# A change to a kernel

A Trainium2 kernel in raw Bass. Each change is traced through the code before it is run; then its result is given, and at the end why.

## The inputs

The reference program's inputs, by name, type and shape:

~~~text
x: float32 [6250, 128]
src: int32 [200000]
dst: int32 [200000]
edge_weight: float32 [200000]
L0_gnn_weight: float32 [3, 128, 128]
L0_gnn_w_ih: float32 [384, 128]
L0_gnn_w_hh: float32 [384, 128]
L0_gnn_b_ih: float32 [384]
L0_gnn_b_hh: float32 [384]
L1_gnn_W0: float32 [128, 128]
L1_gnn_b0: float32 [128]
L1_gnn_W1: float32 [128, 128]
L1_gnn_b1: float32 [128]
L1_gnn_W2: float32 [128, 128]
L1_gnn_b2: float32 [128]
~~~

## The kernel

This version passes the check below. Parts that the changes do not touch are left out, as marked.

~~~python
from contextlib import ExitStack
import concourse.bass as bass
from concourse import mybir
# ... lines 4 to 9 stand in the diff
N_NODES = 6250
N_EDGES = 200000
N_LAYERS = 3
# ... lines 13 to 20 left out
TILES = -(-N_NODES // P)
NODES = TILES * P
# ... lines 23 to 25 left out
GW = NODES // GROUPS
# ... lines 27 to 29 left out
SLABS = 7
SH = TILES // SLABS
ROW = TILES * SUB
# ... lines 33 to 42 stand in the diff
STRIPS_PER_GATHER = WIN * LANES // SUB
BATCHES_PER_GATHER = STRIPS_PER_GATHER * STRIP_BATCHES
EB = 125
BLOCKS = N_EDGES // EB
# ... lines 47 to 53 stand in the diff
        def sb(name, shape, dt=F32):
            return ctx.enter_context(nc.sbuf_tensor(name, shape, dt))
        def sem(name):
            return ctx.enter_context(nc.semaphore(name))
        adj_w = nc.dram_tensor("adj_w", [SIZE + P], F32).ap()
        adj_c = nc.dram_tensor("adj_c", [SIZE + P], F32).ap()
        adj_h = nc.dram_tensor("adj_h", [SIZE], F16).ap()
        def strip_rows(adj):
            return adj[0:SIZE].rearrange("(u p e) -> u p e", p=P, e=ROW)
# ... lines 63 to 69 stand in the diff
            return shared[:, NODES + i * GW:NODES + (i + 1) * GW]
        Y = sb("Y", [P, TILES, P])
        ring = sb("ring", [P, SLABS, PARTS, SH, SUB])
        ident = sb("ident", [P, P])
# ... lines 74 to 88 left out
        x_tops = sb("x_tops", [P, GROUPS])
        x_top = sb("x_top", [P, 1])
        bound = sb("bound", [P, 1])
# ... lines 92 to 108 stand in the diff
        dst_r = sb("dst_r", [EB, EB], I32)
        w_r = sb("w_r", [EB, EB])
        same = sb("same", [EB, EB])
        both = sb("both", [EB, EB])
        junk = sb("junk", [EB, EB])
        earlier = sb("earlier", [EB, EB])
        thresholds = sb("thresholds", [EB, STRIPS - 1])
        tjunk = sb("tjunk", [EB, STRIPS - 1])
        row_id = sb("row_id", [EB, 1])
        w_sum = sb("w_sum", [EB, 1])
        count = sb("count", [EB, 1])
        n_before = sb("n_before", [EB, 1])
        lo_i = sb("lo_i", [EB, 1], I32)
# ... lines 122 to 125 left out
        ps = ctx.enter_context(nc.psum_tensor("ps", [P, 8, 512], F32))
        s_const = sem("s_const")
# ... lines 128 to 137 left out
        s_setp = sem("s_setp")
# ... lines 139 to 161 left out
        s_yh = sem("s_yh")
        s_mark = sem("s_mark")
        s_tops = sem("s_tops")
# ... lines 165 to 174 stand in the diff
        s_colv = sem("s_colv")
        s_hot = sem("s_hot")
        s_hotw = sem("s_hotw")
        s_bmm = sem("s_bmm")
        s_bev = sem("s_bev")
# ... lines 180 to 182 left out
        s_mark_dve = sem("s_mark_dve")
        s_mark_pool = sem("s_mark_pool")
        s_mark_pe = sem("s_mark_pe")
# ... lines 186 to 198 stand in the diff
        SET0 = 1
        SET_ALL = SET0 + NC + 3 + 1
        ring_flat = ring[:, :, :, :, :].rearrange("p s u h c -> p (s u h c)")
        def prep(i, dt=F32, width=GATHERS * SLOTS):
            v = ring_flat[0:LANES, i * GATHERS * SLOTS:i * GATHERS * SLOTS + width]
            return v if dt == F32 else v.bitcast(dt)
        def by_window(v, width=SLOTS):
            return v.rearrange("p (g e) -> p g e", e=width)
        strip_w = ring_flat[:, 0:2 * ROW].rearrange("p (b h c) -> p b h c", b=2, h=TILES)
# ... lines 208 to 215 stand in the diff
        Y_low = y_flat[:, NODES // 2:NODES].bitcast(F16).rearrange("p (t f) -> p t f", f=P)
        out_buf = ring_flat[:, 0:NODES].rearrange("p (t f) -> p t f", f=P)
        def group(t, g):
            return t[:, bass.ds(g * GW, GW)]
        def tile_cols(t, n=1):
            return slice(t * P, (t + n) * P)
# ... lines 222 to 227 stand in the diff
            sp.dma_start(w_raw[:, 0:3, :], w_ih.rearrange("(c p) f -> p c f", p=P)).then_inc(s_in, 16)
            sp.dma_start(w_raw[:, 3:6, :], w_hh.rearrange("(c p) f -> p c f", p=P)).then_inc(s_in, 16)
# ... lines 230 to 241 stand in the diff
                with sp.Fori(0, GATHERS) as t:
                    for b in range(STRIPS_PER_GATHER):
                        u = STRIPS_PER_GATHER * t + b
                        sp.wait_ge(s_bev, 2 * BUFS + 2 * STRIP_BATCHES * (u + 1))
                        for adj, strip in ((adj_w, strip_w), (adj_h, strip_h)):
                            sp.dma_start(strip_rows(adj)[bass.ds(u, 1), :, :].rearrange("o p e -> (o p) e"),
                                         strip[:, b, :, :].rearrange("p h c -> p (h c)"))\
                              .then_inc(s_strip[b], 16)
                        sp.wait_ge(s_strip[b], 32 * (t + 1))
                        sp.sem_inc(s_sfree, 1)
            with sp.Else():
                sp.wait_ge(s_zfill, 1)
# ... lines 254 to 257 left out
                with sp.Fori(0, BLOCKS) as b:
                    edges = bass.ds(b * EB, EB)
                    sp.wait_ge(s_bv, START + BV * b)
                    cols = [(src_c, src), (dst_c, dst)]
                    for k, (t, a) in enumerate(cols):
                        sp.dma_start(t[:, :], a[edges].rearrange("(p o) -> p o", o=1)).then_inc(s_ld[k], 16)
# ... lines 264 to 266 left out
                sp.wait_ge(s_scattered, START + BLOCKS)
            sp.sem_inc(s_built, 1)
            def stream(adj, dest, first):
                with sp.Fori(0, N_LAYERS) as l:
                    with sp.Fori(0, GROUPS) as g:
                        n = (first + l) * GROUPS + g
                        for s in range(SLABS):
                            sp.wait_ge(s_used, SLABS * n + s + 1)
# ... lines 275 to 282 left out
            for j, (c, n) in enumerate(CHUNKS):
                sp.wait_ge(s_outa, j + 1)
# ... lines 285 to 287 left out
                else:
                    sp.dma_start(out[FULL * P:N_NODES, :], out_buf[0:TAIL, FULL, :]).then_inc(s_out, 16)
            sp.wait_ge(s_out, 16 * NC)
        @block.gpsimd
        def _(pool):
            pool.memset(ident[:, :], 0.0).then_inc(s_const, 1)
            pool.memset(earlier[:, :], 1.0).then_inc(s_const, 1)
            pool.wait_ge(s_const, 2)
            pool.affine_select(out=ident[:, :], in_=ident[:, :], compare_op=ALU.not_equal, fill=1.0,
                               base=0, pattern=[[-1, P]], channel_multiplier=1).then_inc(s_const, 1)
            pool.affine_select(out=earlier[:, :], in_=earlier[:, :], compare_op=ALU.is_gt, fill=0.0,
                               base=0, pattern=[[-1, EB]], channel_multiplier=1).then_inc(s_const, 1)
            pool.iota(thresholds[:, :], pattern=[[SUB, STRIPS - 1]], base=SUB, channel_multiplier=0,
                      allow_small_or_imprecise_dtypes=True).then_inc(s_const, 1)
            pool.iota(row_id[:, :], pattern=[[0, 1]], base=0, channel_multiplier=1,
                      allow_small_or_imprecise_dtypes=True).then_inc(s_const, 1)
            pool.memset(eps_t[:, :], EPS).then_inc(s_const, 1)
            pool.memset(averager[:, :], 1.0 / P).then_inc(s_const, 1)
            pool.memset(x_tops[:, :], NORM_BOUND).then_inc(s_const, 1)
            pool.iota(bases[:, :], pattern=[[WIN * LANES, GATHERS]], base=0, channel_multiplier=WIN,
# ... lines 308 to 341 stand in the diff
                    pool.wait_ge(s_bv, START + BV * (b + 1))
                    pool.sem_inc(s_mark_pool, 1)
                    for adj, val, s in ((adj_w, w_sum, s_scw), (adj_c, count, s_scc)):
                        pool.indirect_dma_start(out=adj.rearrange("(e o) -> e o", o=1),
                                                out_offset=bass.IndirectOffsetOnAxis(ap=cell[:, 0:1], axis=0),
                                                in_=val[:, :], in_offset=None, compute_op=ALU.add).then_inc(s, 16)
                    pool.wait_ge(s_scw, 16 * (b + 1))
                    pool.wait_ge(s_scc, 16 * (b + 1))
                    pool.sem_inc(s_scattered, 1)
        @block.tensor
        def _(pe):
            pe.sem_inc(s_used, SLABS)
            pe.sem_inc(s_evac, FREE)
            pe.sem_inc(s_gate, FREE)
            for s in (s_gv, s_rz, s_n, s_ye, s_bv, s_scattered):
                pe.sem_inc(s, START)
            pe.sem_inc(s_bmm, BUFS)
            pe.sem_inc(s_bev, 2 * BUFS)
            pe.sem_inc(s_sfree, AHEAD)
            pe.sem_inc(s_cent, AHEAD)
            pe.sem_inc(s_std, AHEAD)
            pe.wait_ge(s_const, N_CONST)
            pe.wait_ge(s_in, 16 * N_IN)
            for j, (c, n) in enumerate(CHUNKS):
                if j >= 2:
                    pe.wait_ge(s_setv, SET0 + j - 1)
                for k in range(n):
                    mm = pe.transpose(ps[:, 6 + j % 2, k * P:(k + 1) * P], Y[:, c + k, :], ident[:, :])
                mm.then_inc(s_setp, 1)
            for j in range(9):
                mm = pe.transpose(ps[:, j // 4, (j % 4) * P:(j % 4 + 1) * P], w_raw[:, j, :], ident[:, :])
            mm.then_inc(s_setp, 1)
            pe.wait_ge(s_setv, SET_ALL)
            def node_major(layer, w):
                for j, (c, n) in enumerate(CHUNKS):
                    pe.wait_ge(s_ye, START + NC * layer + max(j - 1, 0))
                    for k in range(n):
                        mm = pe.matmul(ps[:, 6 + j % 2, k * P:(k + 1) * P], xT[:, tile_cols(c + k)], w,
                                       start=True, stop=True)
                    mm.then_inc(s_yp, 1)
                pe.wait_ge(s_ye, START + NC * layer + NC)
                pe.sem_inc(s_mark_pe, 1)
            def aggregate(n, bank, last=True):
                pe.wait_ge(s_evac, n + 1)
                for s in range(SLABS):
                    pe.wait_ge(s_slab[s], 16 * (n + 1))
                    for k in range(SH):
                        h = s * SH + k
                        mm = pe.matmul(ps[:, bank, 0:GW], Y[:, h, :], ring[:, s, :, k, :],
                                       start=(h == 0), stop=(last and h == TILES - 1))
                    mm.then_inc(s_used, 1)
            def gates(n, par, g):
                xg = xT[:, bass.ds(g * GW, GW)]
# ... lines 395 to 397 left out
                for bank, c in ((2, 0), (3, 1)):
                    pe.matmul(ps[:, bank, 0:GW], wT[:, c, :], aggS[par], start=True, stop=False)
# ... lines 400 to 433 stand in the diff
                n0 = l * GROUPS
                pe.wait_ge(s_gv, START + GV * n0)
                node_major(l, gw[:, bass.ds(l, 1), :].rearrange("p o f -> p (o f)"))
# ... lines 437 to 465 left out
            with pe.If(fits):
                with pe.Fori(0, N_LAYERS) as l:
# ... lines 468 to 473 left out
                    pe.transpose(ps[:, 3, 0:P], w_row[:, :], ident[:, :]).then_inc(s_bnd, 1)
                    pe.wait_ge(s_sc, SC * l + 9)
                    for j, (c, n) in enumerate(CHUNKS):
                        pe.wait_ge(s_ye, START + NC * layer + max(j - 3, 0))
                        for k in range(n):
                            mm = pe.matmul(ps[:, 4 + j % 4, k * P:(k + 1) * P], xT[:, tile_cols(c + k)], wcur[:, :],
                                           start=True, stop=True)
                        mm.then_inc(s_yp, 1)
                    pe.wait_ge(s_ye, START + NC * layer + NC)
                    pe.sem_inc(s_mark_pe, 1)
                    with pe.Fori(0, GROUPS // 2) as i:
                        for par in range(2):
                            n = n0 + 2 * i + par
                            pe.wait_ge(s_evac, n + 1)
                            for s in range(SLABS):
                                pe.wait_ge(s_slab[s], 16 * (n + 1))
                                for k in range(SH):
                                    for part in (Y_high, Y_low):
                                        mm = pe.matmul(ps[:, par, 0:GW], part[:, s * SH + k, :], ring_h[:, s, :, k, :],
                                                       start=(s == 0 and k == 0 and part is Y_high), stop=False)
                                mm.then_inc(s_used, 1)
# ... lines 495 to 510 left out
            for j, (c, n) in enumerate(CHUNKS):
# ... lines 512 to 514 left out
                for k in range(n):
                    mm = pe.transpose(ps[:, 4 + j % 4, k * P:(k + 1) * P], xT[:, tile_cols(c + k)], ident[:, :])
                mm.then_inc(s_outp, 1)
        @block.scalar
        def _(act):
# ... lines 520 to 523 left out
            for k, b in enumerate((b0, b1, b2)):
                act.dma_start(bg[:, k:k + 1], b.rearrange("(p o) -> p o", o=1)).then_inc(s_in, 16)
            def evac(n, par):
                act.wait_ge(s_used, SLABS * (n + 2))
                act.wait_ge(s_gate, n + 1)
                act.activation(aggS[par], ps[:, par, 0:GW], ACT.Copy).then_inc(s_evac, 1)
# ... lines 530 to 534 left out
                act.wait_ge(s_gv, START + GV * n + 2)
                act.activation(n_t, t_t, ACT.Tanh).then_inc(s_n, 1)
# ... lines 537 to 557 stand in the diff
                evac(n0, 0)
                with act.Fori(0, GROUPS // 2 - 1) as i:
# ... lines 560 to 567 left out
            def layer_norm(which):
                with act.Fori(0, GROUPS) as g:
                    act.wait_ge(s_cent, AHEAD + which * GROUPS + g + 1)
                    act.activation(group(y_flat, g), group(xT, g), ACT.Square).then_inc(s_sq, 1)
# ... lines 572 to 578 left out
            with act.Fori(0, GROUPS) as g:
                act.wait_ge(s_norm, g + 1)
                act.activation(group(resT, g), group(xT, g), ACT.Copy).then_inc(s_res, 1)
            with act.If(fits):
                with act.Fori(0, N_LAYERS) as l:
                    for j, (c, n) in enumerate(CHUNKS):
                        act.wait_ge(s_yp, NC * (N_LAYERS + l) + j + 1)
# ... lines 586 to 604 left out
            for j, (c, n) in enumerate(CHUNKS):
                act.wait_ge(s_outp, j + 1)
                act.activation(out_buf[:, c:c + n, :],
                               ps[:, 4 + j % 4, 0:n * P].rearrange("p (t f) -> p t f", f=P), ACT.Copy)\
                   .then_inc(s_outa, 1)
        @block.vector
        def _(dve):
            dve.memset(Y[:, FULL, :], 0.0).then_inc(s_setv, 1)
            for j, (c, n) in enumerate(CHUNKS):
                dve.wait_ge(s_setp, j + 1)
                dve.tensor_copy(xT[:, tile_cols(c, n)], ps[:, 6 + j % 2, 0:n * P]).then_inc(s_setv, 1)
            dve.wait_ge(s_setp, NC + 1)
            for j in range(3):
                n = min(4, 9 - 4 * j)
                dve.tensor_copy(wT[:, 4 * j:4 * j + n, :], ps[:, j, 0:n * P].rearrange("p (c f) -> p c f", f=P))\
                   .then_inc(s_setv, 1)
# ... lines 621 to 688 stand in the diff
                    for s in s_ld:
                        dve.wait_ge(s, 16 * (b + 1))
                    dve.wait_ge(s_scattered, START + b)
                    done = [0]
                    def step(ins):
                        done[0] += 1
                        ins.then_inc(s_bv, 1)
                        if done[0] < BV:
                            dve.wait_ge(s_bv, START + BV * b + done[0])
                    strip, major, minor, col, rep, keep, m1, m2 = (scal[:, i:i + 1] for i in range(8))
                    step(dve.tensor_scalar(same[:, :], src_r[:, :], src_c[:, 0:1], None, ALU.is_equal))
                    step(dve.scalar_tensor_tensor(out=both[:, :], in0=dst_r[:, :], scalar=dst_c[:, 0:1], in1=same[:, :],
                                                  op0=ALU.is_equal, op1=ALU.mult))
# ... lines 702 to 707 left out
                    step(dve.tensor_scalar(tjunk[:, :], thresholds[:, :], m1, 0.0, ALU.is_le, ALU.add,
                                           accum_out=strip))
# ... lines 710 to 723 left out
                    dve.sem_inc(s_mark_dve, 1)
# ... lines 725 to 729 left out
            def take_node_major(layer):
                for j, (c, n) in enumerate(CHUNKS):
                    dve.wait_ge(s_yp, NC * layer + j + 1)
                    dve.tensor_copy(Y[:, c:c + n, :], ps[:, 6 + j % 2, 0:n * P].rearrange("p (c f) -> p c f", f=P))\
                       .then_inc(s_ye, 1)
            with dve.Fori(0, N_LAYERS) as l:
                take_node_major(l)
                with dve.Fori(0, GROUPS) as g:
# ... lines 738 to 742 left out
                    dve.scalar_tensor_tensor(out=t_t, in0=ps[:, 5, 0:GW], scalar=bhh[:, 2:3], in1=r_t,
                                             op0=ALU.add, op1=ALU.mult).then_inc(s_gv, 1)
                    dve.wait_ge(s_gv, START + GV * n + 1)
                    dve.scalar_tensor_tensor(out=t_t, in0=ps[:, 4, 0:GW], scalar=bih[:, 2:3], in1=t_t,
                                             op0=ALU.add, op1=ALU.add).then_inc(s_gv, 1)
                    dve.wait_ge(s_n, START + n + 1)
                    dve.tensor_tensor(xg, xg, n_t, ALU.subtract).then_inc(s_gv, 1)
                    dve.wait_ge(s_gv, START + GV * n + 3)
                    dve.wait_ge(s_rz, START + 2 * n + 2)
                    dve.tensor_tensor(xg, xg, z_t, ALU.mult).then_inc(s_gv, 1)
                    dve.wait_ge(s_gv, START + GV * n + 4)
                    dve.tensor_tensor(xg, xg, n_t, ALU.add).then_inc(s_gv, 1)
            def layer_norm(which):
                with dve.Fori(0, GROUPS) as g:
                    dve.tensor_tensor(group(xT, g), group(xT, g), group(resT, g), ALU.add).then_inc(s_sum, 1)
# ... lines 758 to 763 left out
                with dve.Fori(0, GROUPS) as g:
                    n = which * GROUPS + g
                    dve.wait_ge(s_std, AHEAD + n + 1)
                    dve.reciprocal(group(y_flat, g), group(y_flat, g)).then_inc(s_rec, 1)
                    dve.wait_ge(s_rec, n + 1)
                    dve.tensor_tensor(group(xT, g), group(xT, g), group(y_flat, g), ALU.mult).then_inc(s_norm, 1)
            dve.wait_ge(s_gv, START + GV * N_LAYERS * GROUPS)
            layer_norm(0)
            with dve.If(fits):
                with dve.Fori(0, N_LAYERS) as l:
# ... lines 774 to 776 left out
                    def sc_step(ins, wait=True):
                        scaled[0] += 1
                        ins.then_inc(s_sc, 1)
                        if wait:
                            dve.wait_ge(s_sc, SC * l + scaled[0])
                    def one(t):
# ... lines 783 to 794 left out
                    sc_step(dve.tensor_copy(bcur[:, :], bg[:, bass.ds(l, 1)]), wait=False)
                    assert scaled[0] == SC
                    for j, (c, n) in enumerate(CHUNKS):
                        dve.wait_ge(s_yh, NC * l + j + 1)
                        dve.tensor_tensor(Y_low[:, c:c + n, :],
                                          ps[:, 4 + j % 4, 0:n * P].rearrange("p (t f) -> p t f", f=P),
                                          Y_high[:, c:c + n, :], ALU.subtract).then_inc(s_ye, 1)
                    with dve.Fori(0, GROUPS) as g:
                        dve.wait_ge(s_evac, FREE + layer * GROUPS + g + 1)
                        dve.sem_inc(s_mark, 1)
                        dve.tensor_reduce(x_tops[:, bass.ds(g, 1)], group(xT, g), mybir.AxisListType.X, ALU.max)\
                           .then_inc(s_tops, 1)
                    dve.wait_ge(s_tops, (l + 1) * GROUPS)
            with dve.Else():
                with dve.Fori(0, N_LAYERS) as l:
                    dve.wait_ge(s_evac, FREE + (N_LAYERS + l) * GROUPS)
                    dve.tensor_copy(wcur[:, :], wT[:, bass.ds(6 + l, 1), :].rearrange("p o f -> p (o f)")).then_inc(s_cur, 1)
                    dve.tensor_copy(bcur[:, :], bg[:, bass.ds(l, 1)]).then_inc(s_cur, 1)
                    take_node_major(N_LAYERS + l)
# ... lines 814 to 820 stand in the diff
    import concourse.bacc as _bacc
# ... lines 822 to 827 stand in the diff
        arrays[f"in_{name}"] = a
        args.append(nc.dram_tensor(f"in_{name}", a.shape, _mybir.dt.from_np(a.dtype), kind="ExternalInput").ap())
    args.append(nc.dram_tensor("out_0", (N_NODES, P), _mybir.dt.float32, kind="ExternalOutput").ap())
    gnn_program(nc, *args)
    r = _run(nc, [arrays], core_ids=[0])
    return r.results[0]["out_0"]
~~~

## The check

Each version is built for the chip and then run in the instruction-level simulator with its race detector on. The run must end, and the outputs must be finite and agree with the reference within bounds. A version can fail by a data race, a semaphore race, a deadlock, NaN or inf, wrong values, a read of memory that it has not written, or a refusal by the build. The simulator fills memory that was never written with NaN and refuses most reads of bytes that still belong to an earlier tile.

## Change 1, to the kernel above

~~~diff
--- before.py
+++ after.py
@@ -4,6 +4,7 @@
 F32 = mybir.dt.float32
 I32 = mybir.dt.int32
 F16 = mybir.dt.float16
+BF16 = mybir.dt.bfloat16
 ALU = mybir.AluOpType
 ACT = mybir.ActivationFunctionType
 P = 128
@@ -33,10 +34,13 @@
 SIZE = STRIPS * P * ROW
 WIN = 2
 SLOTS = P
+SHARE = SLOTS // WIN
 LANES = 112
 GATHERS = NODES // WIN // LANES
 WINDOWS = GATHERS * LANES
-KEYS = WIN * TILES
+FOREIGN = P
+PREPS = 4
+PG = GATHERS // PREPS
 BATCH = 4
 BUFS = 4
 STRIP_BATCHES = SUB // WIN // BATCH
@@ -47,7 +51,7 @@
 CHUNK = 4
 CHUNKS = [(c, min(CHUNK, TILES - c)) for c in range(0, TILES, CHUNK)]
 NC = len(CHUNKS)
-def gnn_program(nc, x, src, dst, edge_weight, gnn_w, w_ih, w_hh, b_ih, b_hh,
+def gnn_program(nc, x, src, dst, firsts, edge_weight, gnn_w, w_ih, w_hh, b_ih, b_hh,
                 W0, b0, W1, b1, W2, b2, out):
     ctx = ExitStack()
     with ctx:
@@ -63,7 +67,7 @@
         def strips(adj):
             return adj[0:SIZE].rearrange("(u p h c) -> p u h c", p=P, h=TILES, c=SUB)
         xT = sb("xT", [P, NODES])
-        shared = sb("shared", [P, 3 * WINDOWS])
+        shared = sb("shared", [P, 3 * (WINDOWS + LANES)])
         columns = shared[:, :].rearrange("p (k w) -> p k w", k=3)
         resT = shared[:, 0:NODES]
         def gate_buffer(i):
@@ -92,17 +96,27 @@
         expo = sb("expo", [P, 1], I32)
         scale = sb("scale", [P, 1], I32)
         unscale = sb("unscale", [P, 1], I32)
-        firsts = nc.dram_tensor("firsts", [BLOCKS], I32).ap()
         bases = sb("bases", [LANES, GATHERS])
         n_blocks = sb("n_blocks", [LANES, GATHERS])
         in_block = sb("in_block", [LANES, GATHERS])
         block_i = sb("block_i", [LANES, GATHERS], I32)
-        start_i = sb("start_i", [LANES, GATHERS], I32)
-        covered = sb("covered", [LANES, 1])
+        starts = sb("starts", [LANES, GATHERS])
+        starts_i = sb("starts_i", [LANES, GATHERS], I32)
+        below = sb("below", [LANES, WIN + 1, GATHERS])
+        places = sb("places", [LANES, WIN, GATHERS])
+        degrees = sb("degrees", [LANES, WIN, GATHERS])
+        take = sb("take", [LANES, WIN, GATHERS + 2])
+        take_i = sb("take_i", [LANES, WIN, GATHERS + 2], I32)
+        take_now = sb("take_now", [LANES, WIN], I32)
+        slot_lo = sb("slot_lo", [LANES, WIN, GATHERS + 1])
+        slot_hi = sb("slot_hi", [LANES, WIN, GATHERS + 1])
+        disorder = sb("disorder", [LANES, PREPS])
+        covered = sb("covered", [LANES, 2])
+        slot_iota = sb("slot_iota", [LANES, SHARE])
         ones = sb("ones", [LANES, 1])
         flag = sb("flag", [1, 1], I32)
         iota_lo = sb("iota_lo", [P, P])
-        iota_key = sb("iota_key", [P, KEYS])
+        iota_key = sb("iota_key", [P, TILES])
         src_c = sb("src_c", [EB, 1], I32)
         dst_c = sb("dst_c", [EB, 1], I32)
         src_r = sb("src_r", [EB, EB], I32)
@@ -165,10 +179,12 @@
         s_out = sem("s_out")
         s_first = sem("s_first")
         s_pv = sem("s_pv")
-        s_rows = sem("s_rows")
-        s_wdst = sem("s_wdst")
+        s_rows = [sem(f"s_rows{c}") for c in range(PREPS)]
+        s_wdst = [sem(f"s_wdst{c}") for c in range(PREPS)]
+        s_take = sem("s_take")
         s_wsrc = sem("s_wsrc")
         s_wwgt = sem("s_wwgt")
+        s_key = sem("s_key")
         s_cov = sem("s_cov")
         s_flag = sem("s_flag")
         s_colp = sem("s_colp")
@@ -186,13 +202,21 @@
         GV = 5
         BV = 19
         N_IN = 17
-        N_CONST = 13
+        N_CONST = 17
         AHEAD = 2
-        PREP_CNT = 1 + GATHERS
-        PREP_START = PREP_CNT + 2 + 4
-        PREP_COVER = PREP_START + 4
-        PREP_ALL = PREP_COVER + 4
-        COL_BANKS = 3 * GATHERS // 4
+        KEY_STEPS = 7
+        QUARTER = BATCHES_PER_GATHER // 4
+        BLOCK_STEPS, START_STEPS, DEGREE_STEPS = PG + 2, 4, 9
+        order = [("block", 0)]
+        for c in range(1, PREPS):
+            order += [("block", c), ("start", c - 1)] + ([("degree", c - 2)] if c > 1 else [])
+        order += [("start", PREPS - 1), ("degree", PREPS - 2), ("degree", PREPS - 1)]
+        BLOCKS_READY, STARTS_READY, steps = {}, {}, 1
+        for kind, c in order:
+            steps += {"block": BLOCK_STEPS, "start": START_STEPS, "degree": DEGREE_STEPS}[kind]
+            if kind != "degree":
+                (BLOCKS_READY if kind == "block" else STARTS_READY)[c] = steps
+        PREP_ALL = steps + 9
         START = 1
         FREE = 2
         SC = 9
@@ -208,8 +232,21 @@
         strip_h = ring_flat[:, 2 * ROW:3 * ROW].bitcast(F16).rearrange("p (b h c) -> p b h c", b=2, h=TILES)
         y_flat = Y[:, :, :].rearrange("p t f -> p (t f)")
         hot_lo = y_flat[:, 0:BUFS * BATCH * P].rearrange("p (b w l) -> p b w l", b=BUFS, w=BATCH)
-        hot_key = y_flat[:, BUFS * BATCH * P:BUFS * BATCH * (P + 2 * KEYS)].rearrange(
-            "p (b w k x) -> p b w k x", b=BUFS, w=BATCH, k=2)
+        after_lo = BUFS * BATCH * P
+        hot_key = y_flat[:, after_lo:after_lo + BUFS * BATCH * TILES].rearrange("p (b w x) -> p b w x", b=BUFS, w=BATCH)
+        after_key = after_lo + BUFS * BATCH * TILES
+        hot_weight = y_flat[:, after_key:after_key + BUFS * BATCH * TILES]\
+            .rearrange("p (b w x) -> p b w x", b=BUFS, w=BATCH)
+        after_weight = after_key + BUFS * BATCH * TILES
+        bits_lo, bits_key = (
+            y_flat[:, start:start + BUFS * BATCH * width].bitcast(BF16)
+            .rearrange("p (b w x h) -> p b w x h", b=BUFS, w=BATCH, h=2)[:, :, :, :, 1]
+            for start, width in ((0, P), (after_lo, TILES)))
+        def stage(i, dt=F32):
+            v = y_flat[0:LANES, after_weight + i * SLOTS:after_weight + (i + 1) * SLOTS]
+            return v if dt == F32 else v.bitcast(dt)
+        src_now, weight_now, key_now, lo_now, int_now, from_lo, to_hi = range(7)
+        SPARE = BATCH * WIN * TILES
         ring_h = ring_flat[:, 0:SLABS * GW * SH // 2].bitcast(F16).rearrange(
             "p (s u h c) -> p s u h c", s=SLABS, u=PARTS, h=SH)
         Y_high = y_flat[:, 0:NODES // 2].bitcast(F16).rearrange("p (t f) -> p t f", f=P)
@@ -222,6 +259,8 @@
         block = ctx.enter_context(nc.Block())
         @block.sync
         def _(sp):
+            sp.dma_start(prep(4, I32, BLOCKS), firsts.rearrange("(o b) -> o b", o=1).to_broadcast([LANES, BLOCKS]))\
+              .then_inc(s_first, 16)
             sp.wait_ge(s_setv, 1)
             sp.dma_start(Y[:, 0:FULL, :], x[0:FULL * P, :].rearrange("(t p) f -> p t f", p=P)).then_inc(s_in, 16)
             sp.dma_start(Y[0:TAIL, FULL, :], x[FULL * P:N_NODES, :]).then_inc(s_in, 16)
@@ -230,12 +269,6 @@
             for k, w in enumerate((W0, W1, W2)):
                 sp.dma_start(w_raw[:, 6 + k, :], w).then_inc(s_in, 16)
             sp.dma_start(gw[:, :, :], gnn_w.rearrange("l i o -> i l o")).then_inc(s_in, 16)
-            with nc.allow_non_contiguous_dma(reason="one destination of each block"):
-                sp.dma_start(firsts.rearrange("(b o) -> b o", o=1),
-                             dst.rearrange("(b e) -> b e", e=EB)[:, 0:1]).then_inc(s_first, 16)
-            sp.wait_ge(s_first, 16)
-            sp.dma_start(prep(4, I32, BLOCKS), firsts.rearrange("(o b) -> o b", o=1).to_broadcast([LANES, BLOCKS]))\
-              .then_inc(s_first, 16)
             sp.wait_ge(s_flag, 1)
             fits = sp.value_load(flag[0:1, 0:1], min_val=0, max_val=1)
             with sp.If(fits):
@@ -308,34 +341,75 @@
                       allow_small_or_imprecise_dtypes=True).then_inc(s_const, 1)
             pool.iota(iota_lo[:, :], pattern=[[1, P]], base=0, channel_multiplier=0,
                       allow_small_or_imprecise_dtypes=True).then_inc(s_const, 1)
-            pool.iota(iota_key[:, :], pattern=[[1, KEYS]], base=0, channel_multiplier=0,
+            pool.iota(iota_key[:, :], pattern=[[1, TILES]], base=-FOREIGN, channel_multiplier=0,
+                      allow_small_or_imprecise_dtypes=True).then_inc(s_const, 1)
+            pool.iota(slot_iota[:, :], pattern=[[1, SHARE]], base=0, channel_multiplier=0,
                       allow_small_or_imprecise_dtypes=True).then_inc(s_const, 1)
             pool.memset(ones[:, :], 1.0).then_inc(s_const, 1)
-            pool.wait_ge(s_pv, PREP_CNT + 2)
+            pool.memset(take[:, :, :], 0.0).then_inc(s_const, 1)
+            pool.memset(slot_lo[:, :, :], 0.0).then_inc(s_const, 1)
+            pool.memset(slot_hi[:, :, :], 0.0).then_inc(s_const, 1)
             rows = by_window(prep(3, I32, GATHERS * EB), EB)
-            for g in range(GATHERS):
-                pool.indirect_dma_start(out=rows[:, g, :], out_offset=None, in_=dst.rearrange("(b e) -> b e", e=EB),
-                                        in_offset=bass.IndirectOffsetOnAxis(ap=block_i[:, g:g + 1], axis=0))\
-                    .then_inc(s_rows, 16)
-            pool.wait_ge(s_pv, PREP_START)
-            for i, arr, dt, s in ((1, dst, I32, s_wdst), (0, src, I32, s_wsrc), (2, edge_weight, F32, s_wwgt)):
-                for g in range(GATHERS):
-                    pool.indirect_dma_start(out=by_window(prep(i, dt))[:, g, :], out_offset=None,
-                                            in_=arr.rearrange("(e o) -> e o", o=1),
-                                            in_offset=bass.IndirectOffsetOnAxis(ap=start_i[:, g:g + 1], axis=0))\
-                        .then_inc(s, 16)
+            def gather_blocks(c):
+                pool.wait_ge(s_pv, BLOCKS_READY[c])
+                for g in range(c * PG, (c + 1) * PG):
+                    pool.indirect_dma_start(out=rows[:, g, :], out_offset=None, in_=dst.rearrange("(b e) -> b e", e=EB),
+                                            in_offset=bass.IndirectOffsetOnAxis(ap=block_i[:, g:g + 1], axis=0))\
+                        .then_inc(s_rows[c], 16)
+            def gather_destinations(c):
+                pool.wait_ge(s_pv, STARTS_READY[c])
+                for g in range(c * PG, (c + 1) * PG):
+                    pool.indirect_dma_start(out=by_window(prep(1, I32))[:, g, :], out_offset=None,
+                                            in_=dst.rearrange("(e o) -> e o", o=1),
+                                            in_offset=bass.IndirectOffsetOnAxis(ap=starts_i[:, g:g + 1], axis=0))\
+                        .then_inc(s_wdst[c], 16)
+            gather_blocks(0)
+            for c in range(1, PREPS):
+                gather_blocks(c)
+                gather_destinations(c - 1)
+            gather_destinations(PREPS - 1)
             pool.wait_ge(s_flag, 1)
             fits = pool.value_load(flag[0:1, 0:1], min_val=0, max_val=1)
             with pool.If(fits):
-                pool.wait_ge(s_colv, COL_BANKS)
+                def gather(arr, dt, to, s):
+                    for d in range(WIN):
+                        pool.indirect_dma_start(out=stage(to, dt)[:, d * SHARE:(d + 1) * SHARE], out_offset=None,
+                                                in_=arr.rearrange("(e o) -> e o", o=1),
+                                                in_offset=bass.IndirectOffsetOnAxis(ap=take_now[:, d:d + 1], axis=0))\
+                            .then_inc(s, 16)
+                def gather_sources(t):
+                    pool.tensor_copy(take_now[:, :].rearrange("p (d o) -> p d o", o=1), take_i[:, :, bass.ds(t, 1)])\
+                        .then_inc(s_take, 1)
+                    pool.wait_ge(s_take, t + 1)
+                    pool.sem_inc(s_mark_pool, 1)
+                    gather(src, I32, src_now, s_wsrc)
+                pool.wait_ge(s_pv, PREP_ALL)
+                pool.wait_ge(s_setp, NC)
+                gather_sources(0)
+                gather(edge_weight, F32, weight_now, s_wwgt)
+                pool.wait_ge(s_key, KEY_STEPS)
+                pool.wait_ge(s_colp, 1)
+                pool.wait_ge(s_wwgt, 16 * WIN)
+                gather_sources(1)
+                gather(edge_weight, F32, weight_now, s_wwgt)
                 with pool.Fori(0, GATHERS) as t:
+                    pool.wait_ge(s_colv, t + 1)
                     for k in range(BATCHES_PER_GATHER):
+                        if k == QUARTER:
+                            pool.wait_ge(s_key, KEY_STEPS * (t + 2))
+                            pool.wait_ge(s_wwgt, 16 * WIN * (t + 2))
+                            pool.sem_inc(s_mark_pool, 1)
+                            gather_sources(t + 2)
+                        if k == 2 * QUARTER:
+                            pool.wait_ge(s_colp, t + 2)
+                            pool.sem_inc(s_mark_pool, 1)
+                            gather(edge_weight, F32, weight_now, s_wwgt)
                         n = BATCHES_PER_GATHER * t + k
                         pool.wait_ge(s_hot, 2 * n + 1)
                         pool.sem_inc(s_mark_pool, 1)
                         weight = columns[:, 2, bass.ds(BATCH * n, BATCH)].rearrange("p (w o) -> p w o", o=1)
-                        pool.tensor_tensor(hot_key[:, k % BUFS, :, 1, :], hot_key[:, k % BUFS, :, 0, :],
-                                           weight.to_broadcast([P, BATCH, KEYS]), ALU.mult).then_inc(s_hotw, 1)
+                        pool.tensor_tensor(hot_weight[:, k % BUFS, :, :], hot_key[:, k % BUFS, :, :],
+                                           weight.to_broadcast([P, BATCH, TILES]), ALU.mult).then_inc(s_hotw, 1)
             with pool.Else():
                 pool.wait_ge(s_zero, 16 * 2 * STRIPS)
                 with pool.Fori(0, BLOCKS) as b:
@@ -400,34 +474,37 @@
                     pe.matmul(ps[:, bank, 0:GW], wT[:, 3 + c, :], xg, start=False, stop=True)
                 pe.matmul(ps[:, 4, 0:GW], wT[:, 2, :], aggS[par], start=True, stop=True)
                 pe.matmul(ps[:, 5, 0:GW], wT[:, 5, :], xg, start=True, stop=True).then_inc(s_gate, 1)
-            pe.wait_ge(s_pv, PREP_COVER)
-            pe.matmul(ps[0:1, 4, 0:1], covered[:, :], ones[:, :], start=True, stop=True).then_inc(s_cov, 1)
             pe.wait_ge(s_pv, PREP_ALL)
-            pe.wait_ge(s_wwgt, 16 * GATHERS)
+            for c in range(2):
+                mm = pe.matmul(ps[0:1, 4, 0:1], covered[:, c:c + 1], ones[:, :], start=(c == 0), stop=(c == 1))
+            mm.then_inc(s_cov, 1)
             pe.wait_ge(s_flag, 1)
-            for j in range(COL_BANKS):
-                kind, first = divmod(4 * j, GATHERS)
-                values = by_window(prep((5, 1, 2)[kind]))
-                if j >= 4:
-                    pe.wait_ge(s_colv, j - 3)
-                for k in range(4):
-                    mm = pe.transpose(ps[:, j % 4, k * LANES:(k + 1) * LANES], values[:, first + k, :],
-                                      ident[0:LANES, 0:LANES])
-                mm.then_inc(s_colp, 1)
             fits = pe.value_load(flag[0:1, 0:1], min_val=0, max_val=1)
             with pe.If(fits):
-                pe.wait_ge(s_colv, COL_BANKS)
+                def slots_to_partitions(t):
+                    pe.wait_ge(s_key, KEY_STEPS * (t + 1))
+                    pe.wait_ge(s_wwgt, 16 * WIN * (t + 1))
+                    for kind, v in enumerate((key_now, lo_now, weight_now)):
+                        mm = pe.transpose(ps[:, kind, SPARE:SPARE + LANES], stage(v), ident[0:LANES, 0:LANES])
+                    mm.then_inc(s_colp, 1)
+                slots_to_partitions(0)
                 with pe.Fori(0, GATHERS) as t:
                     for k in range(BATCHES_PER_GATHER):
+                        if k == 2 * QUARTER:
+                            pe.wait_ge(s_colv, t + 1)
+                            slots_to_partitions(t + 1)
                         n = BATCHES_PER_GATHER * t + k
+                        buf = k % BUFS
+                        pe.wait_ge(s_hot, 2 * n + 2)
                         pe.wait_ge(s_hotw, n + 1)
-                        pe.wait_ge(s_hot, 2 * n + 2)
                         pe.wait_ge(s_bev, 2 * (n + 1))
-                        for w in range(BATCH):
-                            place = ps[:, 2 * (k % BUFS) + w // 2, (w % 2) * 256:(w % 2) * 256 + 2 * KEYS]
-                            mm = pe.matmul(place, hot_lo[:, k % BUFS, w, :],
-                                           hot_key[:, k % BUFS, w, :, :].rearrange("p k x -> p (k x)"),
-                                           start=True, stop=True)
+                        for lo, key, kind in ((bits_lo, bits_key, 0), (hot_lo, hot_weight, 1)):
+                            for w in range(BATCH):
+                                for d in range(WIN):
+                                    slots = slice(d * SHARE, (d + 1) * SHARE)
+                                    at = (w * WIN + d) * TILES
+                                    mm = pe.matmul(ps[:, 2 * buf + kind, at:at + TILES], lo[slots, buf, w, :],
+                                                   key[slots, buf, w, :], start=True, stop=True)
                         mm.then_inc(s_bmm, 1)
             pe.wait_ge(s_built, 1)
             with pe.Fori(0, N_LAYERS) as l:
@@ -537,21 +614,25 @@
             act.wait_ge(s_flag, 1)
             fits = act.value_load(flag[0:1, 0:1], min_val=0, max_val=1)
             with act.If(fits):
+                def take_columns(t):
+                    act.wait_ge(s_colp, t + 1)
+                    act.activation(columns[:, :, bass.ds(LANES * t, LANES)], ps[:, 0:3, SPARE:SPARE + LANES], ACT.Copy)\
+                       .then_inc(s_colv, 1)
+                take_columns(0)
                 with act.Fori(0, GATHERS) as t:
                     for k in range(BATCHES_PER_GATHER):
+                        if k == 2 * QUARTER:
+                            take_columns(t + 1)
                         n = BATCHES_PER_GATHER * t + k
                         b, part = divmod(k, STRIP_BATCHES)
                         if part == 0:
                             act.wait_ge(s_sfree, STRIPS_PER_GATHER * t + b + 1)
                         act.wait_ge(s_bmm, BUFS + n + 1)
-                        banks = ps[:, 2 * (k % BUFS):2 * (k % BUFS) + 2, :].rearrange("p b (w x) -> p (b w) x", w=2)
-                        for kind in range(2):
-                            strip = (strip_h, strip_w)[kind]
+                        for kind, strip in enumerate((strip_h, strip_w)):
                             cells = strip[:, b, :, part * BATCH * WIN:(part + 1) * BATCH * WIN]
-                            act.activation(
-                                cells.rearrange("p h (w d) -> p w d h", d=WIN),
-                                banks[:, :, kind * KEYS:(kind + 1) * KEYS].rearrange("p w (d h) -> p w d h", d=WIN),
-                                ACT.Copy).then_inc(s_bev, 1)
+                            act.activation(cells.rearrange("p h c -> p c h"),
+                                           ps[:, 2 * (k % BUFS) + kind, 0:SPARE].rearrange("p (c h) -> p c h", h=TILES),
+                                           ACT.Copy).then_inc(s_bev, 1)
             act.wait_ge(s_setv, SET_ALL)
             with act.Fori(0, N_LAYERS) as l:
                 n0 = l * GROUPS
@@ -621,68 +702,102 @@
             dve.tensor_tensor(brz[:, :], bih[:, 0:2], bhh[:, 0:2], ALU.add).then_inc(s_setv, 1)
             dve.wait_ge(s_const, N_CONST)
             prepared = [0]
-            def prep_step(ins, wait=True):
+            def prep_step(ins):
                 prepared[0] += 1
                 ins.then_inc(s_pv, 1)
-                if wait:
-                    dve.wait_ge(s_pv, prepared[0])
-            dve.wait_ge(s_first, 32)
+                dve.wait_ge(s_pv, prepared[0])
+            dve.wait_ge(s_first, 16)
             firsts_f = prep(5, F32, BLOCKS)
             prep_step(dve.tensor_copy(firsts_f, prep(4, I32, BLOCKS)))
-            for g in range(GATHERS):
-                prep_step(dve.tensor_scalar(prep(0, F32, BLOCKS), firsts_f, bases[:, g:g + 1], 0.0, ALU.is_lt, ALU.add,
-                                            accum_out=n_blocks[:, g:g + 1]))
-            prep_step(dve.tensor_scalar(n_blocks[:, :], n_blocks[:, :], -1.0, 0.0, ALU.add, ALU.max))
-            prep_step(dve.tensor_copy(block_i[:, :], n_blocks[:, :]))
-            dve.wait_ge(s_rows, 16 * GATHERS)
             rows = by_window(prep(3, I32, GATHERS * EB), EB)
-            below = by_window(prep(5, F32, GATHERS * EB), EB)
-            base_of = bases[:, :].rearrange("p (g o) -> p g o", o=1)
-            prep_step(dve.tensor_tensor(below, rows, base_of.to_broadcast([LANES, GATHERS, EB]), ALU.is_lt))
-            prep_step(dve.tensor_reduce(in_block[:, :], below, mybir.AxisListType.X, ALU.add))
-            prep_step(dve.scalar_tensor_tensor(out=in_block[:, :], in0=n_blocks[:, :], scalar=float(EB),
-                                               in1=in_block[:, :], op0=ALU.mult, op1=ALU.add))
-            prep_step(dve.tensor_scalar(start_i[:, :], in_block[:, :], float(N_EDGES - SLOTS), None, ALU.min))
-            assert prepared[0] == PREP_START
-            dve.wait_ge(s_wdst, 16 * GATHERS)
-            rel, inside = prep(3), prep(4)
-            prep_step(dve.tensor_tensor(by_window(rel), by_window(prep(1, I32)),
-                                        base_of.to_broadcast([LANES, GATHERS, SLOTS]), ALU.subtract))
-            prep_step(dve.tensor_scalar(inside, rel, 0.0, None, ALU.is_ge))
-            prep_step(dve.scalar_tensor_tensor(out=prep(5), in0=rel, scalar=float(WIN), in1=inside,
-                                               op0=ALU.is_lt, op1=ALU.mult))
-            prep_step(dve.tensor_tensor_reduce(inside, inside, prep(5), 1.0, 0.0, ALU.mult, ALU.add, covered[:, :]))
-            assert prepared[0] == PREP_COVER
+            def base_of(part, width):
+                return bases[:, part].rearrange("p (g o) -> p g o", o=1).to_broadcast([LANES, PG, width])
+            def prepare_block(c, part):
+                for g in range(c * PG, (c + 1) * PG):
+                    prep_step(dve.tensor_scalar(prep(0, F32, BLOCKS), firsts_f, bases[:, g:g + 1], 0.0, ALU.is_lt,
+                                                ALU.add, accum_out=n_blocks[:, g:g + 1]))
+                prep_step(dve.tensor_scalar(n_blocks[:, part], n_blocks[:, part], -1.0, 0.0, ALU.add, ALU.max))
+                prep_step(dve.tensor_copy(block_i[:, part], n_blocks[:, part]))
+            def prepare_start(c, part):
+                dve.wait_ge(s_rows[c], 16 * PG)
+                less = by_window(prep(4, F32, PG * EB), EB)
+                prep_step(dve.tensor_tensor(less, rows[:, part, :], base_of(part, EB), ALU.is_lt))
+                prep_step(dve.tensor_reduce(in_block[:, part], less, mybir.AxisListType.X, ALU.add))
+                prep_step(dve.scalar_tensor_tensor(out=starts[:, part], in0=n_blocks[:, part], scalar=float(EB),
+                                                   in1=in_block[:, part], op0=ALU.mult, op1=ALU.add))
+                prep_step(dve.tensor_scalar(starts_i[:, part], starts[:, part], float(N_EDGES - SLOTS), None, ALU.min))
+            def prepare_degree(c, part):
+                dve.wait_ge(s_wdst[c], 16 * PG)
+                rel, less = by_window(prep(2, F32, PG * SLOTS)), by_window(prep(4, F32, PG * SLOTS))
+                prep_step(dve.tensor_tensor(rel, by_window(prep(1, I32))[:, part, :], base_of(part, SLOTS),
+                                            ALU.subtract))
+                for d in range(WIN + 1):
+                    prep_step(dve.tensor_scalar(less, rel, float(d), None, ALU.is_lt))
+                    prep_step(dve.tensor_reduce(below[:, d, part], less, mybir.AxisListType.X, ALU.add))
+                falls = less[:, :, 0:SLOTS - 1]
+                prep_step(dve.tensor_tensor(falls, rel[:, :, 0:SLOTS - 1], rel[:, :, 1:SLOTS], ALU.is_gt))
+                prep_step(dve.tensor_scalar(falls, falls, 1.0, 0.0, ALU.mult, ALU.add, accum_out=disorder[:, c:c + 1]))
+            for kind, c in order:
+                part = slice(c * PG, (c + 1) * PG)
+                {"block": prepare_block, "start": prepare_start, "degree": prepare_degree}[kind](c, part)
+            real = slice(0, GATHERS)
+            prep_step(dve.tensor_scalar(starts[:, :], starts[:, :], float(N_EDGES - SLOTS), None, ALU.min))
+            prep_step(dve.tensor_tensor(places[:, :, :], below[:, 0:WIN, :],
+                                        starts[:, :].rearrange("p (o g) -> p o g", o=1)
+                                        .to_broadcast([LANES, WIN, GATHERS]), ALU.add))
+            prep_step(dve.tensor_tensor(degrees[:, :, :], below[:, 1:WIN + 1, :], below[:, 0:WIN, :], ALU.subtract))
+            prep_step(dve.tensor_scalar(take[:, :, real], places[:, :, :], float(N_EDGES - SHARE), None, ALU.min))
+            prep_step(dve.tensor_copy(take_i[:, :, :], take[:, :, :]))
+            prep_step(dve.tensor_tensor(slot_lo[:, :, real], places[:, :, :], take[:, :, real], ALU.subtract))
+            prep_step(dve.tensor_tensor(slot_hi[:, :, real], slot_lo[:, :, real], degrees[:, :, :], ALU.add))
+            prep_step(dve.tensor_scalar(degrees[:, :, :], degrees[:, :, :], float(SHARE), 0.0, ALU.min, ALU.add,
+                                        accum_out=covered[:, 0:1]))
+            prep_step(dve.tensor_scalar(disorder[:, :], disorder[:, :], float(-1), 0.0, ALU.mult, ALU.add,
+                                        accum_out=covered[:, 1:2]))
+            assert prepared[0] == PREP_ALL
             dve.wait_ge(s_cov, 1)
             dve.tensor_scalar(flag[:, :], ps[0:1, 4, 0:1], float(N_EDGES), None, ALU.is_equal).then_inc(s_flag, 1)
-            dve.wait_ge(s_wsrc, 16 * GATHERS)
-            prep_step(dve.tensor_scalar(prep(4, I32), prep(0, I32), 7, None, ALU.logical_shift_right))
-            prep_step(dve.scalar_tensor_tensor(out=prep(5), in0=rel, scalar=float(TILES), in1=prep(4, I32),
-                                               op0=ALU.mult, op1=ALU.add))
-            prep_step(dve.tensor_scalar(prep(4, I32), prep(0, I32), P - 1, None, ALU.bitwise_and))
-            prep_step(dve.tensor_copy(prep(1), prep(4, I32)))
-            assert prepared[0] == PREP_ALL
-            for j in range(COL_BANKS):
-                kind, first = divmod(4 * j, GATHERS)
-                dve.wait_ge(s_colp, j + 1)
-                dve.tensor_copy(columns[:, kind, first * LANES:(first + 4) * LANES], ps[:, j % 4, 0:4 * LANES])\
-                   .then_inc(s_colv, 1)
-            dve.wait_ge(s_colv, COL_BANKS)
+            dve.wait_ge(s_flag, 1)
             fits = dve.value_load(flag[0:1, 0:1], min_val=0, max_val=1)
             with dve.If(fits):
+                def by_share(v):
+                    return v.rearrange("p (d e) -> p d e", e=SHARE)
+                def make_keys(t):
+                    made = [0]
+                    def key_step(ins):
+                        made[0] += 1
+                        ins.then_inc(s_key, 1)
+                        dve.wait_ge(s_key, KEY_STEPS * t + made[0])
+                    def edge_of(bounds):
+                        return bounds[:, :, bass.ds(t, 1)].to_broadcast([LANES, WIN, SHARE])
+                    slot = slot_iota[:, :].rearrange("p (o e) -> p o e", o=1).to_broadcast([LANES, WIN, SHARE])
+                    key_step(dve.tensor_tensor(by_share(stage(from_lo)), slot, edge_of(slot_lo), ALU.is_ge))
+                    key_step(dve.tensor_tensor(by_share(stage(to_hi)), slot, edge_of(slot_hi), ALU.is_lt))
+                    key_step(dve.tensor_tensor(stage(to_hi), stage(to_hi), stage(from_lo), ALU.mult))
+                    dve.wait_ge(s_wsrc, 16 * WIN * (t + 1))
+                    key_step(dve.tensor_scalar(stage(int_now, I32), stage(src_now, I32), 7, None,
+                                               ALU.logical_shift_right))
+                    key_step(dve.scalar_tensor_tensor(out=stage(key_now), in0=stage(to_hi), scalar=float(-FOREIGN),
+                                                      in1=stage(int_now, I32), op0=ALU.mult, op1=ALU.add))
+                    key_step(dve.tensor_scalar(stage(int_now, I32), stage(src_now, I32), P - 1, None, ALU.bitwise_and))
+                    key_step(dve.tensor_copy(stage(lo_now), stage(int_now, I32)))
+                    assert made[0] == KEY_STEPS
+                make_keys(0)
                 with dve.Fori(0, GATHERS) as t:
+                    dve.wait_ge(s_colv, t + 1)
                     for k in range(BATCHES_PER_GATHER):
+                        if k == QUARTER:
+                            dve.wait_ge(s_colp, t + 1)
+                            make_keys(t + 1)
                         n = BATCHES_PER_GATHER * t + k
                         dve.wait_ge(s_bmm, n + 1)
                         def column(kind, width):
                             c = columns[:, kind, bass.ds(BATCH * n, BATCH)].rearrange("p (w o) -> p w o", o=1)
                             return c.to_broadcast([P, BATCH, width])
-                        dve.tensor_tensor(hot_key[:, k % BUFS, :, 0, :],
-                                          iota_key[:, :].rearrange("p (o x) -> p o x", o=1).to_broadcast([P, BATCH, KEYS]),
-                                          column(0, KEYS), ALU.is_equal).then_inc(s_hot, 1)
-                        dve.tensor_tensor(hot_lo[:, k % BUFS, :, :],
-                                          iota_lo[:, :].rearrange("p (o x) -> p o x", o=1).to_broadcast([P, BATCH, P]),
-                                          column(1, P), ALU.is_equal).then_inc(s_hot, 1)
+                        for hot, iota, kind, width in ((hot_key, iota_key, 0, TILES), (hot_lo, iota_lo, 1, P)):
+                            values = iota[:, :].rearrange("p (o x) -> p o x", o=1).to_broadcast([P, BATCH, width])
+                            dve.tensor_tensor(hot[:, k % BUFS, :, :], values, column(kind, width), ALU.is_equal)\
+                               .then_inc(s_hot, 1)
             with dve.Else():
                 dve.memset(ring_flat[:, 0:ROW], 0.0).then_inc(s_zfill, 1)
                 with dve.Fori(0, BLOCKS) as b:
@@ -814,7 +929,7 @@
             dve.wait_ge(s_evac, FREE + 2 * N_LAYERS * GROUPS)
             dve.wait_ge(s_res, GROUPS)
             layer_norm(1)
-_INS = ['x', 'src', 'dst', 'edge_weight', 'L0_gnn_weight', 'L0_gnn_w_ih', 'L0_gnn_w_hh', 'L0_gnn_b_ih', 'L0_gnn_b_hh',
+_INS = ['x', 'src', 'dst', 'firsts', 'edge_weight', 'L0_gnn_weight', 'L0_gnn_w_ih', 'L0_gnn_w_hh', 'L0_gnn_b_ih', 'L0_gnn_b_hh',
         'L1_gnn_W0', 'L1_gnn_b0', 'L1_gnn_W1', 'L1_gnn_b1', 'L1_gnn_W2', 'L1_gnn_b2']
 def kernel(**inputs):
     import numpy as _np
@@ -822,6 +937,7 @@
     from concourse import mybir as _mybir
     from concourse.bass_utils import run_bass_kernel_spmd as _run
     nc = _bacc.Bacc("TRN2", target_bir_lowering=False, num_devices=1)
+    inputs["firsts"] = inputs["dst"][::EB]
     arrays, args = {}, []
     for name in _INS:
         a = _np.ascontiguousarray(inputs[name])
~~~

### Trace

1. The diff, in order.
- Constants: SHARE=64, FOREIGN=128, PREPS=4, PG=7; KEYS is dropped. The signature gains `firsts`, now an input holding `dst[::EB]`.
- SBUF: `shared` grows to 3*(3136+112)=9744 columns. `take`, `take_i`, `take_now`, `slot_lo`, `slot_hi`, `below`, `places`, `degrees`, `disorder`, `slot_iota` are new; `iota_key` is narrowed.
- Semaphores: `s_rows` and `s_wdst` become lists; `s_take` and `s_key` are new. N_CONST is 17 and PREP_ALL is computed.
- Views of Y: `hot_lo`, `hot_key`, `hot_weight`, bf16 high-half views, seven `stage` areas. SPARE=392.
- sync: a single firsts load.
- gpsimd: gathers in four parts, then per-trip source and weight gathers.
- - tensor: cover matmul, transposes into banks 0 to 2 at columns 392:504, and two 64-row matmuls per window and kind.
- scalar: `take_columns` inside the loop and one bank per evacuation.
- vector: new preparation and `make_keys`.

2. Sizes. TILES=49, NODES=6272, GATHERS=6272/2/112=28. `strip_w` has b=2, so STRIPS_PER_GATHER=2, SUB=112, STRIP_BATCHES=14, BATCHES_PER_GATHER=28, QUARTER=7. SPARE+LANES=504, within 512. `shared` grows by 1344 bytes and the other additions are small.

3. Does the constant count hold? Added increments: `slot_iota` and memsets of `take`, `slot_lo`, `slot_hi`. 13+4=17=N_CONST. The vector engine waits for N_CONST before touching them.

4. Preparation counts. Block: 7+2=9=PG+2. Start: 4. Degree: 1+3*2+2=9. Tail: `starts`, `places`, `degrees`, `take`, `take_i`, `slot_lo`, `slot_hi`, two covers =9. These match PREP_ALL. Can the order lock? Pool issues blocks 0, blocks 1, destinations 0, blocks 2, destinations 1. Vector does block 1, start 0, block 2, start 1, degree 0; degree 0 needs `s_wdst[0]`, issued after STARTS_READY[0], already met. No cycle.

5. Preparation memory. `less` reuses prep(4), whose int firsts were already copied to prep(5) by a waited step. `rows` in prep(3) uses 3500 of 3584 words. Each `rows` part is read after its own `s_rows[c]`. This closes.

6. Values. fp32 1.0 is 0x3F800000, so its high half is bf16 1.0 and its low half is 0; the bits views are right. Key = (src>>7) - 128 inside the share, matched by `iota_key` base -128; outside, 0..48 never matches -128..-80. Cell c = 2w+d goes to `at=(w*WIN+d)*TILES`, read as "(c h)". The values look right.

7. Index ranges. `take_i` has 30 columns; the last `gather_sources(t + 2)` is 29. `slot_lo` has 29; the last `make_keys(t + 1)` is 28. `columns` per kind has 3248; `take_columns(28)` ends at 3248. All fit.

8. Key loop, trip t=0. Pool gathers sources 0 and weights 0. Vector finishes keys 0 (`s_key`=7), PE transposes (`s_colp`=1), and pool gathers sources 1 and weights 1. At k=7 vector waits `s_colp`≥1, so `key_now` is free, and makes keys 1 after `s_wsrc`≥64. Pool waits `s_key`≥14 and `s_wwgt`≥64, then rewrites `take_now`. At k=14 PE transposes trip 1 and pool waits `s_colp`≥2 before weights 2. No cycle and no overwrite here.

9. Can PE's mid-loop transposes meet ACT in a bank? At k=14 PE runs `pe.wait_ge(s_colv, t + 1)`, then waits on `s_key` and `s_wwgt`, and writes banks 0, 1, 2. Batch 12 lives in banks 0, 1 and batch 13 in 2, 3. PE's latest evacuation wait is at k=13: `pe.wait_ge(s_bev, 2 * (n + 1))` with t=0 gives 28. The semaphore starts at 8, so it proves 10 batches evacuated, 0 to 9. ACT may still be reading batch 12 from bank 0, columns 0:392, while PE writes columns 392:504. `s_colv`=1 dates from before the loop, the key steps come from vector's k=7, and the weight gather is older still. None covers ACT's evacuation of batch 12. The Trainium skill's PSUM page says any two engines in one bank and quadrant at once collide even at disjoint columns. This is an unordered bank conflict.

10. The reverse direction. ACT runs `take_columns(t + 1)` after evacuating batch 13 and reads banks 0:3. PE at k=16 writes banks 0, 1 after `s_bev`≥34, which proves only batches 0 to 12. Hot inputs for k=16 wait on matmuls (`s_bmm`) rather than on `s_colv` 2. A second unordered pair on the same banks.

11. Matmul row tiles. `slots` is 0:64 then 64:128, both into bank `2 * buf + kind` with no wait between. The Trainium skill's PSUM page says writes from different row tiles into one bank and quadrant may collide. Whether the simulator models this is not printed; it is one more hazard of the same kind.

12. Do the surplus gathers at the end have a waiter? In trip t=27 pool issues `gather_sources(29)` at k=7 and the weights of 29 at k=14. Their completions bring `s_wsrc` and `s_wwgt` to 32*30=960. The largest waits are `dve.wait_ge(s_wsrc, 16 * WIN * (t + 1))` called with 28, so 928, and `pe.wait_ge(s_wwgt, ...)` with 28, also 928; pool's own wait on `s_wwgt` is 32*29=928. No printed line waits for 960.

13. What do those DMAs overlap? The `stage` base is 2048+784+784=3616; `src_now` is 3616..3743 and `weight_now` 3744..3871, in Y tiles 28 to 30. After the If, vector runs `take_node_major(0)`, writing `Y[:, c:c + n, :]` over all tiles after `s_built`, `s_setv` and `s_yp`. `s_yp` comes from PE's node-major matmuls, which wait on `s_gv`, `s_ye` and `s_built`; SP's strip stores behind `s_built` wait on `s_bev`, not on these gathers. Thus a DMA write and a vector write to the same SBUF bytes are unordered. The order is missing on every schedule, though the DMA would normally land first in time.

14. Other ends. `take_columns(28)` writes into padding that crosses gate buffers, but ACT's next write there, in `evac`, waits on `s_used`, which PE raises behind `s_built`, and SP raises that after its waits on `s_bev`. The flag is read after `s_flag`, and bank 4 is not reused before `s_flag`. Neither adds a fault.

15. Weighing. Values, counts and progress hold. The first fault met is the bank 0 to 2 overlap at k=14 between PE transposes and ACT evacuation, then ACT's column read against PE at k=16. The last gathers into `stage` against the Y rewrite are a separate missing order. The forecast is a data race.

Verdict before the run: it fails with a data race (chance of passing: 14 in 100).

### Result

The version failed with a data race.

~~~text
PsumBankConflict: PSUM bank conflict (core 0): PE WRITE(ps) and the earlier PE WRITE(ps) both use PSUM bank 0, partitions 0-31, and nothing orders them: the earlier instruction is PE instruction #64 and engine PE is only synchronized with PE instructions through #63. PSUM collision: two Tensor Engine matmuls from different row tiles (stationary operands at SBUF partitions 0 and 64, tiling mode 64x128) write the same PSUM bank quadrant (partitions 0-127 and 0-127) without ordering. The PE array runs different row tiles of one tiling mode concurrently; on trn2 this is NRT error 1004 (PSUM_COLLISION) at 4 or more fp32 columns per matmul and silently wrong sums at 1-2 columns.
Prior Instruction I-1446 :  PE Matmult wait:S[s_bev]>=R[PE_tmp_1443] out=[dt.float32@ps_set:[[4096, 128], [1, 49]]] in=[dt.bfloat16@Y_set+4097:[[12544, 64], [2, 49]], dt.bfloat16@Y_set+1:[[12544, 64], [2, 128]]] start_tensor_calc=True stop_tensor_calc=True tile_size=(64, 128) tile_position=(0, 0) 
Current Instruction I-1447 :  PE Matmult out=[dt.float32@ps_set+49:[[4096, 128], [1, 49]]] in=[dt.bfloat16@Y_set+806913:[[12544, 64], [2, 49]], dt.bfloat16@Y_set+802817:[[12544, 64], [2, 128]]] start_tensor_calc=True stop_tensor_calc=True tile_size=(64, 128) tile_position=(64, 0) 
~~~

## Trying a fix

Step 11 found this fault: I-1446 at `tile_position=(0, 0)` and I-1447 at (64, 0) are the d=0 and d=1 matmuls, at columns 0 and 49 of bank 0. A repair gives each half its own bank. Steps 9, 10 and 13 name further missing orders, which need waits on `s_bev`, `s_colv`, `s_wsrc` and `s_wwgt`.

~~~diff
--- before.py
+++ after.py
@@ -493,5 +493,8 @@
                         if k == 2 * QUARTER:
                             pe.wait_ge(s_colv, t + 1)
+                            pe.wait_ge(s_bev, 2 * BUFS + 2 * (BATCHES_PER_GATHER * t + k))
                             slots_to_partitions(t + 1)
+                        if k == 2 * QUARTER + 2:
+                            pe.wait_ge(s_colv, t + 2)
                         n = BATCHES_PER_GATHER * t + k
                         buf = k % BUFS
@@ -503,6 +506,6 @@
                                 for d in range(WIN):
                                     slots = slice(d * SHARE, (d + 1) * SHARE)
-                                    at = (w * WIN + d) * TILES
-                                    mm = pe.matmul(ps[:, 2 * buf + kind, at:at + TILES], lo[slots, buf, w, :],
+                                    at = (kind * BATCH + w) * TILES
+                                    mm = pe.matmul(ps[:, 2 * buf + d, at:at + TILES], lo[slots, buf, w, :],
                                                    key[slots, buf, w, :], start=True, stop=True)
                         mm.then_inc(s_bmm, 1)
@@ -631,6 +634,8 @@
                         for kind, strip in enumerate((strip_h, strip_w)):
                             cells = strip[:, b, :, part * BATCH * WIN:(part + 1) * BATCH * WIN]
-                            act.activation(cells.rearrange("p h c -> p c h"),
-                                           ps[:, 2 * (k % BUFS) + kind, 0:SPARE].rearrange("p (c h) -> p c h", h=TILES),
+                            half = slice(kind * BATCH * TILES, (kind + 1) * BATCH * TILES)
+                            act.activation(cells.rearrange("p h (w d) -> p w d h", d=WIN),
+                                           ps[:, 2 * (k % BUFS):2 * (k % BUFS) + 2, half]
+                                           .rearrange("p d (w h) -> p w d h", h=TILES),
                                            ACT.Copy).then_inc(s_bev, 1)
             act.wait_ge(s_setv, SET_ALL)
@@ -799,4 +804,6 @@
                             dve.tensor_tensor(hot[:, k % BUFS, :, :], values, column(kind, width), ALU.is_equal)\
                                .then_inc(s_hot, 1)
+                dve.wait_ge(s_wsrc, 16 * WIN * (GATHERS + 2))
+                dve.wait_ge(s_wwgt, 16 * WIN * (GATHERS + 2))
             with dve.Else():
                 dve.memset(ring_flat[:, 0:ROW], 0.0).then_inc(s_zfill, 1)
~~~

Bank `2 * buf + d` now takes one row tile only, and kinds with windows fill columns 0:392, so `SPARE` still holds. ACT reads both banks per kind with a four-dimension pattern like the earlier one. At k=14 the new wait needs batch 13 evacuated, which PE has already produced; at k=16 it needs only `take_columns(t + 1)`. Both final gathers reach 960. No cycle appears. A hidden fault in left-out lines or in the 64-row matmuls is the main risk. Chance of passing: 77 in 100.

The patched version passed the check.

The run confirms that the patched version passes; it was not run on a chip. The patch cures the fault. "takes one row tile only" is false for bank 1, which also takes the 112-partition transposes, whose operands start at partition 0; the waits at k=14 and k=16 keep those apart. It also gives up the overlap of PE's transposes with the evacuation of batches 10 to 13: the wait at k=14 covers batches 10 and 11 too, though they lie in banks 4 to 7, which the transposes do not write. No run tested the four added waits alone.

## Why change 1 failed

The deciding rule is the message's own: row tiles of one tiling mode run concurrently, so queue order does not order their writes. The Trainium skill's PSUM page agrees, puts that ordering on software, and measured error 1004 for such writes at 4 or more fp32 columns per matmul. The kernel before the change used whole 128-partition operands `hot_lo[:, k % BUFS, w, :]`, hence no split into row tiles.

A chip would be harmed, since these matmuls write 49 columns each.

The trace in hindsight. The outcome was reached by another ranking. Step 11 named the real pair but only as "may collide".

Step 15 is false: "The first fault met is the bank 0 to 2 overlap at k=14". The reported pair is met at k=0, between the first two matmuls of batch 0.

Steps 9 and 10 recount correctly (28 proves batches 0 to 9, 34 proves 0 to 12), but no run shows them. The patched version waits at k=14 for batches 0 to 13 and at k=16 for `take_columns(t + 1)`.

Steps 12 and 13 (960 against 928) are not shown by a run either; the patched version adds both waits. Step 14's gate-buffer claim rested on left-out lines. The result settles step 11's doubt about the simulator.

To carry over. When a change splits a matmul's contraction into partition slices such as 0:64 and 64:128, check that matmuls from different row tiles of one tiling mode never write one PSUM bank and quadrant without a wait or an explicit drain, even at disjoint columns on the same engine.
